# A change to a kernel

A Trainium2 kernel in raw Bass. Each change is traced through the code before it is run; then its result is given, and at the end why.

## The inputs

The reference program's inputs, by name, type and shape:

~~~text
x: float32 [8192, 128]
src: int32 [262144]
dst: int32 [262144]
edge_attr_9: float32 [262144, 9]
edge_weight: float32 [262144]
L0_gnn_W: float32 [128, 128]
L1_gnn_w0: float32 [32, 1, 32]
L1_gnn_w1: float32 [32, 1, 32]
L1_gnn_w2: float32 [32, 1, 32]
L1_gnn_w3: float32 [32, 1, 32]
L1_gnn_w4: float32 [32, 1, 32]
~~~

## The kernel

This version passes the check below. Parts that the changes do not touch are left out, as marked.

~~~python
from contextlib import ExitStack
import numpy as np
import concourse.bass as bass
from concourse import mybir
ALU = mybir.AluOpType
ACT = mybir.ActivationFunctionType
AX_X = mybir.AxisListType.X
F32 = mybir.dt.float32
BF16 = mybir.dt.bfloat16
I32 = mybir.dt.int32
P = 128
D = 128
MUL = 32
NA = 9
ROW_TILES = 16
HALF_TILES = 8
QUAD_TILES = 4
# ... lines 18 to 22 left out
BANK = 512
# ... lines 24 to 27 left out
GROUP = 8
# ... lines 29 to 35 left out
RING = 12
HALVES = 2
STAGED = 4
AHEAD = 4
SUMMED0 = 9
REST = P // 3
# ... lines 42 to 48 left out
MERGED = 4
QUADS = P // MERGED
TURNS = 3
PLACED = {j * GROUP + i: kind for j, picked in enumerate(PICKED) for kind, _, i in picked}
PART_OF = {j * GROUP + i: part for j, picked in enumerate(PICKED) for _, part, i in picked}
UNPICKED = [k for k in range(QUADS) if k not in PART_OF.values()]
PART_OF.update(zip([c for c in range(QUADS) if c not in PART_OF], UNPICKED))
BLOCK_LIST = [(c, k) for c in sorted(PLACED) for k in BLOCKS[PLACED[c]]]
REST_LIST = [(c, r) for c in sorted(PLACED) for r in range(RESTS_OF[PLACED[c]])]
BLOCK_SLOTS = 24
NEAR0 = 10
WIN = 16
# ... lines 61 to 66 stand in the diff
C_IDENT = 0
C_COEF = C_IDENT + P
C_IOTA = C_COEF + 4 * NA
C_TURN = C_IOTA + WIN0
# ... lines 71 to 76 left out
C_WANTED = C_PLACE + 5
C_BEGUN = C_WANTED + 5
# ... lines 79 to 91 left out
def constants(n_nodes):
# ... lines 93 to 107 left out
    c[:, C_IOTA:C_IOTA + WIN0] = np.arange(WIN0)
    lane = np.arange(P)
    row = np.array([PART_OF[v // MERGED] * MERGED + v % MERGED for v in lane])
    c[lane, C_TURN + row] = 1.0
    c[lane ^ 1, C_SWAP + lane] = 1.0
    c[lane ^ 2, C_SWAP2 + lane] = 1.0
    c[:, C_ROW] = row
    c[:, C_SIGN] = 1.0 - 2.0 * (lane % 2)
# ... lines 116 to 122 stand in the diff
        c[:, C_WANTED + k] = k * P + lane - CENTER
    for r in range(2):
        begin = 2 * P + r * REST
        c[:, C_PLACE + 3 + r] = np.where(spare, begin + lane % REST, begin)
        c[:, C_WANTED + 3 + r] = np.where(spare, begin + lane % REST - CENTER, -1000)
# ... lines 128 to 133 left out
def gnn_kernel(nc, x, src, dst, attr, weight, w_lin, w_tp, consts, out, tables, x1):
    g = Shared()
    g.N = x.shape[0]
    g.E = src.shape[0]
    g.RN = g.E // ROW_EDGES
    g.TN = g.E // P
    g.SRC_PASSES = -(-g.N // WIN0)
    g.PASSES1 = g.N // WIN + 1
    g.NB = g.N // (BATCH * P)
    assert g.RN == P and 2 <= g.NB <= 16 and g.NB % 2 == 0
    assert g.E == P * ROW_EDGES and g.N % 1024 == 0 and g.N <= 2 ** SRC_BITS
    with ExitStack() as ctx:
        def sb(name, shape, dt):
            return ctx.enter_context(nc.sbuf_tensor(name, shape, dt))
# ... lines 148 to 154 stand in the diff
        g.n_pass = sb("n_pass", [P, 3], I32)
        g.w_t = sb("w_t", [P, D], F32)
        g.mix = sb("mix", [P, NA, D], F32)
        g.tile_start = sb("tile_start", [P, g.TN], F32)
# ... lines 159 to 161 left out
        g.row_f = sb("row_f", [P, g.RN], F32)
        with ExitStack() as mid:
            def sm(name, shape, dt):
                return mid.enter_context(nc.sbuf_tensor(name, shape, dt))
# ... lines 166 to 175 left out
    link(nc.vector.scalar_tensor_tensor(out=far, in0=a, scalar=-limit / 2.0, in1=b, op0=ALU.add, op1=ALU.subtract))
# ... lines 177 to 182 left out
def setup(nc, g, src, dst, weight, w_lin, w_tp, consts):
    RN, TN = g.RN, g.TN
    with ExitStack() as ctx:
        def sb(name, shape, dt):
            return ctx.enter_context(nc.sbuf_tensor(name, shape, dt))
        def sem(name):
            return ctx.enter_context(nc.semaphore(name))
# ... lines 190 to 210 left out
        pt = ctx.enter_context(nc.psum_tensor("pt", [P, 4, 512], F32))
# ... lines 212 to 236 left out
        def _(sp):
            sp.dma_start(g.cst[:], consts).then_inc(consts_in, 16)
# ... lines 239 to 241 left out
            for to, from_scalars, from_vectors in loads:
                sp.dma_start(to[0:MUL, :], from_scalars).then_inc(weights_in, 16)
                for i in range(3):
                    sp.dma_start(to[MUL + i:P:3, :], from_vectors).then_inc(weights_in, 16)
        @block.gpsimd
        def _(pool):
            pool.wait_ge(row_no_made, 1)
            pool.sem_inc(g.turn, 1)
            for k, (to, row) in enumerate(((rows_i[0], src), (rows_i[1], dst), (g.w_row, weight))):
                pool.indirect_dma_start(to[:], None, row.rearrange("(r c) -> r c", r=RN),
                                        bass.IndirectOffsetOnAxis(ap=row_no[:], axis=0)).then_inc(rows_in[k], 16)
        @block.vector
        def _(dve):
            steps = [0]
            def link(ins):
                steps[0] += 1
                ins.then_inc(dve_step, 1)
                dve.wait_ge(dve_step, steps[0])
            dve.wait_ge(consts_in, 32)
            nc.vector.tensor_copy(row_no[:], g.cst[:, C_ROW:C_ROW + 1]).then_inc(row_no_made, 1)
            nc.vector.tensor_copy(turn_bf[:], g.cst[:, C_TURN:C_TURN + P]).then_inc(turn_made, 1)
# ... lines 263 to 292 left out
            first = rows_f[1][0:RN, :].rearrange("r (a b e) -> r a b e", b=QUAD_TILES, e=P)[:, :, :, 0]
# ... lines 294 to 317 left out
            set_passes(nc, g, 1, WIN, g.PASSES1, some1[:])
            nc.vector.tensor_copy(g.on[:, 0:1], some[:, 0:1])
            nc.vector.tensor_scalar(g.span_from[:, 1:2], g.span_from[:, 0:1], float(CENTER), None, ALU.add)
            link(nc.vector.tensor_scalar(shown_in[:], g.cst[:, C_IDENT:C_IDENT + P:MERGED], g.span_from[:, 0:1], None,
# ... lines 322 to 328 stand in the diff
                nc.vector.tensor_scalar(g.node_f[:, c, :], pb[:, 1, 0:QUADS], g.cst[:, C_PLACE + c:C_PLACE + c + 1], None,
                                        ALU.add)
        @block.tensor
        def _(pe):
            ident = g.cst[:, C_IDENT:C_IDENT + P]
            turn = g.cst[:, C_TURN:C_TURN + P]
            pe.wait_ge(consts_in, 32)
            n = 0
            for which, q in col_groups:
# ... lines 338 to 340 left out
                for j in range(4):
                    k = 4 * q + j
                    last = nc.tensor.matmul(pt[:, n % 4, j * P:j * P + RN], rows_f[which][0:RN, k * P:(k + 1) * P],
                                            turn, start=True, stop=True)
                last.then_inc(group_done, 1)
# ... lines 346 to 348 left out
            for q in range(4):
                pe.wait_ge(group_out, n - 3)
                for j in range(4):
                    k = 4 * q + j
                    for part in range(2):
                        first = dst_parts[part][0:RN, k:k + 1].to_broadcast([RN, P])
                        last = nc.tensor.matmul(pt[:, n % 4, j * P:j * P + RN], first, turn_bf[:],
                                                start=(part == 0), stop=(part == 1))
                last.then_inc(group_done, 1)
# ... lines 358 to 370 left out
        def _(act):
            nc.scalar.memzero(g.acc[:]).then_inc(acc_zero, 1)
            cols = [g.src_col, g.dst_col]
            for n in range(n_groups):
# ... lines 375 to 382 left out
                nc.scalar.copy(o, i).then_inc(group_out, 1)
# ... lines 384 to 395 left out
def first_edges(nc, g, x, stage):
    n, RN = ROW_EDGES, g.RN
    R = ROW_TILES
    PS = g.SRC_PASSES
    L = MERGED
    GROUPS = QUADS // GROUP
    NF = [len(tiles) for tiles in FETCHED]
# ... lines 403 to 405 left out
    SHARES = BLOCK_SLOTS // STAGED
    RESTS = 3 * BATCHES - SHARES
    assert len(BLOCK_LIST) <= BLOCK_SLOTS and len(REST_LIST) <= RESTS * STAGED
    COLS = QUADS + TURNS - 1
    OFFS = P + L
    PER = L * GROUPS
    LH = L // HALVES
# ... lines 413 to 424 left out
    with ExitStack() as ctx:
        def sb(name, shape, dt):
            return ctx.enter_context(nc.sbuf_tensor(name, shape, dt))
        def sem(name):
            return ctx.enter_context(nc.semaphore(name))
# ... lines 430 to 462 left out
        feat = sb("l_feat", [P, 6 * STAGED + 3, D], F32)
        ones, minus = feat[:, 6 * STAGED, :], feat[:, 6 * STAGED + 1, 0:P // 2].bitcast(BF16)
        first, last = feat[:, 6 * STAGED + 2, 0:R], feat[:, 6 * STAGED + 2, R:2 * R]
        rows_in = [[feat[:, (3 * z + c) * STAGED:(3 * z + c + 1) * STAGED, :] for c in range(3)] for z in range(2)]
        hot_of = [buf[:, i * WIN0:(i + 1) * WIN0] for buf in (g.keys, g.w_row) for i in range(GROUP)]
        got = [ctx.enter_context(nc.psum_tensor(f"got{z}", [P, 2 * BANK], F32)) for z in range(2)]
# ... lines 469 to 488 left out
        first_turned = sem("first_turned")
# ... lines 490 to 503 left out
        feat_in = [sem(f"l_feat_in{i}") for i in range(RING)]
# ... lines 505 to 511 left out
        hot_made = sem("l0_hot_made")
        summed = sem("summed")
# ... lines 514 to 828 left out
            def link(ins):
                steps[0] += 1
                ins.then_inc(step, 1)
                dve.wait_ge(step, steps[0])
# ... lines 833 to 881 left out
            def hots(k, h, s, j):
                dve.wait_ge(staged, h * 3 + 3)
                dve.wait_ge(summed, k + (SUMMED0 - 1))
                for i in range(GROUP):
                    c = j * GROUP + i
                    made = nc.vector.tensor_scalar(hot_of[(j % 2) * GROUP + i], iota[KIND[j][i]], src_of[s % 2][:, c:c + 1],
                                                   w_of[s % 2][:, c:c + 1], ALU.is_equal, ALU.mult)
                made.then_inc(hot_made, 1)
# ... lines 890 to 985 left out
                        pool.inc_swdge_sem(some, [R * L * 16] * len(some), mode="sub")
# ... lines 987 to 989 left out
        def _(pe):
# ... lines 991 to 1048 left out
            def sums(k, h, hf, t, s, j, places):
# ... lines 1050 to 1053 left out
                for i in range(GROUP):
# ... lines 1055 to 1058 left out
                    else:
                        landing = gather_no(j) + GATHERS[j].index(i)
                        pe.wait_ge(feat_in[landing], t * (16 * LH) + ((hf * R * LH + s) * 16 + 16))
# ... lines 1062 to 1065 left out
                made.then_inc(summed, 1)
            def pe_places(t, s, j):
                cols = bass.ds(t * OFFS + (s * QUADS + j * GROUP), GROUP)
# ... lines 1069 to 1075 left out
            pe.sem_inc(g.turn, 1)
            with pe.Fori(0, n_turns) as wd:
                with pe.Fori(0, n_src) as ws:
                    w = wd * PS + ws
                    pe.wait_ge(landings_cleared, w + 1)
                    def slots(hf, t, last):
                        for s in range(LH):
                            for j in range(GROUPS):
                                k = group_no(wd, ws, hf, t, s, j)
                                places = pe_places(t, hf * LH + s, j)
# ... lines 1086 to 1094 left out
def norm_stage(nc, g, name, x_in, x_out, weights):
    NB = g.N // (BATCH * P)
    assert NB % SLOTS == 0 and NB > SLOTS
    with ExitStack() as ctx:
        def sb(n, shape, dt):
            return ctx.enter_context(nc.sbuf_tensor(f"{name}_{n}", shape, dt))
        def sem(n):
            return ctx.enter_context(nc.semaphore(f"{name}_{n}"))
# ... lines 1103 to 1113 left out
        y_made = sem("y_made")
# ... lines 1115 to 1126 left out
        def _(sp):
            sp.sem_inc(free, SLOTS)
            with sp.Fori(0, NB // SLOTS) as i:
                for s in range(SLOTS):
                    b = i * SLOTS + s
                    sp.wait_ge(free, b + 1)
                    sp.dma_start(x_t[s][:], tiles(x_in)[bass.ds(b, 1)].squeeze(0)).then_inc(loaded[s], 16)
        @block.gpsimd
        def _(pool):
            if weights is not None:
                for b in range(NB):
                    pool.wait_ge(y_made, b + 1)
                    nc.gpsimd.memset(g.acc[:, b * (BATCH * P):(b + 1) * (BATCH * P)], 0.0).then_inc(cleared, 1)
        @block.tensor
        def _(pe):
            ident = g.cst[:, C_IDENT:C_IDENT + P]
            for b in range(NB):
                pe.wait_ge(free, b + (SLOTS - 1))
                nodes = g.acc[:, b * (BATCH * P):(b + 1) * (BATCH * P)].rearrange("f (p a) -> f a p", a=BATCH)
                for a in range(BATCH):
                    to = y[:, b % 2, a * P:(a + 1) * P]
                    if weights is not None:
                        last = nc.tensor.matmul(to, nodes[:, a, :], weights, start=True, stop=True)
                    else:
                        last = nc.tensor.transpose(to, nodes[:, a, :], ident)
                last.then_inc(y_made, 1)
        @block.scalar
        def _(act):
# ... lines 1155 to 1157 left out
            def norm(b, s):
                act.wait_ge(shift_made, b + 1)
                for a in range(BATCH):
                    last = nc.scalar.activation(z[s][:, a, :], z[s][:, a, :], ACT.Identity,
                                                bias=shift[s % 2][:, a:a + 1], scale=rstd[s % 2][:, a:a + 1])
                last.then_inc(normed, 1)
            def store(b, s):
                act.wait_ge(normed, b + 1)
                act.dma_start(tiles(x_out)[bass.ds(b, 1)].squeeze(0), z[s][:]).then_inc(stored[s], 16)
# ... lines 1167 to 1184 left out
        def _(dve):
            def measure(i, s, first):
                b = i * SLOTS + s
                dve.wait_ge(y_made, b + 1)
# ... lines 1189 to 1191 left out
                nc.vector.tensor_tensor(z[s][:], x_t[s][:], y[:, s % 2, :].rearrange("p (a d) -> p a d", a=BATCH),
                                        ALU.add).then_inc(free, 1)
# ... lines 1194 to 1199 left out
                dve.sem_inc(g.turn, 1)
# ... lines 1201 to 1203 left out
                nc.vector.tensor_scalar(var[s % 2][:], mv[s % 2][:, :, 1], EPS, None, ALU.add).then_inc(var_made, 1)
            def scale(b, s, first):
# ... lines 1206 to 1210 left out
                nc.vector.scalar_tensor_tensor(shift[s % 2][:], mv[s % 2][:, :, 0], -1.0, rstd[s % 2][:],
                                               ALU.mult, ALU.mult).then_inc(shift_made, 1)
# ... lines 1213 to 1216 left out
            with dve.Fori(1, NB // SLOTS) as i:
                for s in range(SLOTS):
                    measure(i, s, False)
                    scale(i * SLOTS + (s - 1), (s - 1) % SLOTS, False)
# ... lines 1221 to 1243 stand in the diff
        x_t = [sb(f"x_t{i}", [P, BATCH, D], F32) for i in range(2)]
        z_t = [sb(f"z_t{i}", [P, BATCH, D], F32) for i in range(2)]
        x_last = sb("x_last", [P, BATCH, D], F32)
        z_last = sb("z_last", [P, BATCH, D], F32)
        stats = sb("stats", [P, BATCH, 6], F32)
        mv = sb("mv", [P, BATCH, 2], F32)
# ... lines 1250 to 1267 stand in the diff
        x_here = [sem(f"x_here{i}") for i in range(2)]
        x_last_here = sem("x_last_here")
        x_used = sem("x_used")
        y_made = sem("y_made")
# ... lines 1272 to 1282 left out
        block = ctx.enter_context(nc.Block())
# ... lines 1284 to 1286 left out
            return ap.rearrange("(b p a) d -> b p a d", p=P, a=BATCH)
        def batch_of(r):
            return r - EARLY if EARLY <= r < EARLY + NE else None
        def in_slot(w, e):
# ... lines 1291 to 1353 stand in the diff
                nc.scalar.activation(std[:], var[:], ACT.Sqrt).then_inc(std_made, 1)
                act.wait_ge(shift_made, b + 1)
                for a in range(BATCH):
                    done = nc.scalar.activation(z_t[e % 2][:, a, :], z_t[e % 2][:, a, :], ACT.Identity,
                                                bias=shift[:, a:a + 1], scale=rstd[:, a:a + 1])
                done.then_inc(normed, 1)
                act.wait_ge(normed, b + 2)
                act.dma_start(batches(out)[e], z_t[e % 2][:]).then_inc(stored[e % 2], 16)
# ... lines 1362 to 1386 stand in the diff
            for a in range(BATCH):
                done = nc.scalar.activation(z_last[:, a, :], z_last[:, a, :], ACT.Identity, bias=shift[:, a:a + 1],
                                            scale=rstd[:, a:a + 1])
            done.then_inc(last_normed, 1)
            act.wait_ge(last_normed, 1)
            act.dma_start(batches(out)[NE], z_last[:]).then_inc(last_stored, 16)
            passes_run = act.value_load(g.n_pass[0:1, 1:2], min_val=1, max_val=g.PASSES1)
            for s in range(2):
                act.wait_ge(stored[s], passes_run * ((NE + 1 - s) // 2 * 16) + 16)
            act.sem_inc(g.turn, 1)
# ... lines 1397 to 1415 stand in the diff
                cols = bass.ds(r * (R - R // Q) + h * (H - H // Q), H - H // Q)
                places = nc.values_load_multi_w_load_instructions(
                    tile_offs[0:1].rearrange("p a b -> p (a b)")[:, cols], engines=[mybir.EngineType.PE], min_val=0,
# ... lines 1419 to 1469 stand in the diff
                                    ).then_inc(last_turned, 1)
        @block.vector
        def _(dve):
            def layer1_tables(dve):
                TN, Q, R = g.TN, QUAD_TILES, ROW_TILES
                l1_steps = [0]
                def link(ins):
                    l1_steps[0] += 1
                    ins.then_inc(l1_step, 1)
                    dve.wait_ge(l1_step, l1_steps[0])
# ... lines 1480 to 1483 left out
                for wv, m0, m1 in ((g.w_vec[0], 0, 4), (g.w_vec[1], 4, NA)):
                    s4 = [P, m1 - m0, MUL, 3]
# ... lines 1486 to 1492 left out
                offq = off_f[:, 0:TN // Q].rearrange("p (a b) -> p a b", b=R // Q)
                link(nc.vector.tensor_tensor(off4[:, :, 1:Q], by4[:, :, 1:Q],
                                             by4[:, :, 0:1].to_broadcast([P, TN // Q, Q - 1]), ALU.subtract))
                nc.vector.memset(row_offs[:], 0)
                link(nc.vector.tensor_scalar(tile_offs[:], off4[:, :, 1:Q], keep, None, ALU.mult))
                link(nc.vector.tensor_tensor(offq, quad_first, quad_first[:, :, 0:1].to_broadcast([P, RN, R // Q]),
                                             ALU.subtract))
                link(nc.vector.tensor_scalar(row_offs[:, 0:RN, 1:Q], offq[:, :, 1:Q], keep, None, ALU.mult))
# ... lines 1501 to 1544 stand in the diff
                dve.wait_ge(x_here[e % 2], in_slot(w, e) * 16 + 16)
                dve.wait_ge(stored[e % 2], in_slot(w, e) * 16 + 16)
                nc.vector.tensor_tensor(z_t[e % 2][:], x_t[e % 2][:], y[:].rearrange("p (a d) -> p a d", a=BATCH),
                                        ALU.add).then_inc(x_used, 1)
                dve.wait_ge(x_used, b + 3)
# ... lines 1550 to 1552 left out
                dve.sem_inc(g.turn, 1)
# ... lines 1554 to 1556 left out
                nc.vector.tensor_scalar(var[:], mv[:, :, 1], EPS, None, ALU.add).then_inc(var_made, 1)
                dve.wait_ge(std_made, b + 1)
                dve.wait_ge(normed, b + 1)
                nc.vector.reciprocal(rstd[:], std[:]).then_inc(rstd_made, 1)
                dve.wait_ge(rstd_made, b + 1)
                nc.vector.scalar_tensor_tensor(shift[:], mv[:, :, 0], -1.0, rstd[:], ALU.mult,
# ... lines 1563 to 1600 stand in the diff
            dve.wait_ge(x_last_here, 16)
            for a in range(BATCH):
                dve.wait_ge(last_turned, a + 1)
                nc.vector.tensor_tensor(z_last[:, a, :], x_last[:, a, :], quad[:, a, 0:P], ALU.add).then_inc(last_step, 1)
# ... lines 1605 to 1611 left out
            nc.vector.tensor_scalar(var[:], mv[:, :, 1], EPS, None, ALU.add).then_inc(last_step, 1)
# ... lines 1613 to 1615 left out
            nc.vector.scalar_tensor_tensor(shift[:], mv[:, :, 0], -1.0, rstd[:], ALU.mult,
                                           ALU.mult).then_inc(last_step, 1)
# ... lines 1618 to 1634 left out
~~~

## The check

Each version is built for the chip and then run in the instruction-level simulator with its race detector on. The run must end, and the outputs must be finite and agree with the reference within bounds. A version can fail by a data race, a semaphore race, a deadlock, NaN or inf, wrong values, a read of memory that it has not written, or a refusal by the build. The simulator fills memory that was never written with NaN and refuses most reads of bytes that still belong to an earlier tile.

## Change 1, to the kernel above

~~~diff
--- before.py
+++ after.py
@@ -61,6 +61,9 @@
 QUAD_WIN = 56
 GROUP_WIN = 192
 ROW_SLOTS = 2
+OCTET = 8
+TURN_ROW = 4
+START_LAG = 3
 BATCH = 4
 SLOTS = 4
 SPREAD_AT = 4096
@@ -116,7 +119,7 @@
     c[:, C_FLIP] = np.array([1.0, -1.0, -1.0, 1.0])[lane % MERGED]
     n_batches = n_nodes // (BATCH * P)
     done = row - (P - n_batches)
-    c[:, C_BEGUN] = np.where(done >= 0, BATCH * P * np.minimum(done + 1, n_batches - 1), 0)
+    c[:, C_BEGUN] = np.where(done >= 0, BATCH * P * np.minimum(done // 2 * 2 + 2, n_batches - 1), 0)
     spare = lane < 3 * REST
     for k in range(3):
         c[:, C_PLACE + k] = k * P + lane
@@ -148,7 +151,7 @@
         g.turn = ctx.enter_context(nc.semaphore("turn"))
         g.cst = sb("cst", [P, C_ALL], F32)
         g.acc = sb("acc", [P, g.N + BANK], F32)
-        g.src_col = sb("src_col", [P, g.TN + ROW_SLOTS * ROW_TILES], F32)
+        g.src_col = sb("src_col", [P, g.TN + OCTET * ROW_TILES], F32)
         g.dst_col = sb("dst_col", [P, g.TN], F32)
         g.keep = sb("keep", [P, 2], F32)
         g.jump = sb("jump", [P, 2], F32)
@@ -322,7 +325,7 @@
                                          ALU.mult))
             dve.sem_inc(firsts_made, 1)
             dve.wait_ge(group_out, len(col_groups))
-            nc.vector.tensor_copy(g.src_col[:, TN:TN + ROW_SLOTS * ROW_TILES], g.src_col[:, 0:ROW_SLOTS * ROW_TILES])
+            nc.vector.tensor_copy(g.src_col[:, TN:TN + OCTET * ROW_TILES], g.src_col[:, 0:OCTET * ROW_TILES])
             dve.wait_ge(weights_in, 16 * 12)
             dve.wait_ge(firsts_shown, 1)
             for c in range(5):
@@ -1221,23 +1224,25 @@
             scale(NB - 1, SLOTS - 1, False)
 def layer1(nc, g, x1, attr, out):
     RN, TN = g.RN, g.TN
-    H, Q, R = HALF_TILES, QUAD_TILES, ROW_TILES
+    H, Q, R, S, O = HALF_TILES, QUAD_TILES, ROW_TILES, ROW_SLOTS, OCTET
+    OCTETS = RN // O
+    PAIRS = RN // 2
     with ExitStack() as ctx:
         def sb(name, shape, dt):
             return ctx.enter_context(nc.sbuf_tensor(name, shape, dt))
         def sem(name):
             return ctx.enter_context(nc.semaphore(name))
-        zero_bf = sb("zero_bf", [P, NA * QUAD_WIN], BF16)
         off_f = sb("off_f", [P, TN], F32)
         tile_offs = sb("tile_offs", [P, TN // Q, Q - 1], I32)
-        row_offs = sb("row_offs", [P, RN + 1, Q], I32)
-        ids = [[sb(f"ids{z}_{h}", [P, H], I32) for h in range(2)] for z in range(ROW_SLOTS)]
-        feat = [sb(f"feat{z}", [P, R, D], F32) for z in range(ROW_SLOTS)]
-        attr_in = [sb(f"attr_in{z}", [R, P * NA], F32) for z in range(2)]
-        hot = sb("hot", [P, H, WIN], F32)
-        attr_hot = [sb(f"attr_hot{h}", [P, H, NA, WIN], F32) for h in range(2)]
-        group = [sb(f"group{z}", [P, NA, GROUP_WIN], F32) for z in range(2)]
-        quad = ctx.enter_context(nc.psum_tensor("quad", [P, Q, 512], F32))
+        row_offs = sb("row_offs", [P, RN + START_LAG, Q], I32)
+        ids = [sb(f"ids{b}", [P, O // 2 * R], I32) for b in range(2)]
+        feat = [sb(f"feat{z}", [P, R, D], F32) for z in range(S)]
+        attr_in = sb("attr_in", [O * R, P * NA], F32)
+        attr_e = sb("attr_e", [P, NA, O * R], F32)
+        hot = sb("hot", [P, R, WIN], F32)
+        attr_hot = [sb(f"attr_hot{z}", [P, R, NA, WIN], F32) for z in range(2)]
+        group = [sb(f"group{z}", [P, NA, 2, GROUP_WIN], F32) for z in range(2)]
+        quad = ctx.enter_context(nc.psum_tensor("quad", [P, R // Q, 512], F32))
         attr_t = ctx.enter_context(nc.psum_tensor("attr_t", [P, 2, 512], F32))
         mixed = ctx.enter_context(nc.psum_tensor("mixed", [P, 512], F32))
         y = ctx.enter_context(nc.psum_tensor("y", [P, BATCH * P], F32))
@@ -1250,18 +1255,24 @@
         var, std, rstd, shift = [sb(name, [P, BATCH], F32) for name in ("var", "std", "rstd", "shift")]
         NE = g.NB - 1
         EARLY = RN - g.NB
-        zero_made = sem("zero_made")
+        assert EARLY % O == 0 and O % S == 0 and O == 8
+        LOOPED = EARLY // O
+        attr_parts = [(attr_t[:, 0, 0:4 * P], range(0, 4)), (attr_t[:, 1, 0:4 * P], range(4, 8)),
+                      (mixed[:, 2 * GROUP_WIN:2 * GROUP_WIN + P], range(8, NA))]
         move_step = sem("move_step")
         l1_step = sem("l1_step")
         ids_made = sem("ids_made")
-        feat_in = [[sem(f"feat_in{z}_{q}") for q in range(R // Q)] for z in range(ROW_SLOTS)]
-        attr_here = [sem(f"attr_here{z}") for z in range(2)]
-        first_turned = sem("first_turned")
+        feat_in = [[sem(f"feat_in{z}_{h}") for h in range(2)] for z in range(S)]
+        attr_here = sem("attr_here")
+        attr_turned = sem("attr_turned")
+        attr_out = sem("attr_out")
         half_summed = sem("half_summed")
+        quad_zero = sem("quad_zero")
         hot_step = sem("hot_step")
         hot_made = sem("hot_made")
         quad_added = sem("quad_added")
         group_zero = sem("group_zero")
+        pair_mixed = sem("pair_mixed")
         acc_added = sem("acc_added")
         loads_ended = sem("loads_ended")
         landings_cleared = sem("feat_cleared")
@@ -1291,63 +1302,72 @@
             return w * ((NE + 1 - e % 2) // 2) + e // 2
         def passes(eng):
             return eng.Fori(0, eng.value_load(g.n_pass[0:1, 1:2], min_val=1, max_val=g.PASSES1))
-        SUMMED = 2 * RN + 1
-        def pass_begun(w):
-            return w * SUMMED + 2 * ROW_SLOTS
-        def all_mixed(w):
-            return pass_begun(w) + SUMMED
         def summed(w, r, h):
-            return w * SUMMED + r * 2 + (h + 1 + 2 * ROW_SLOTS)
+            return w * (2 * RN) + r * 2 + (h + 1 + 2 * S)
         @block.sync
         def _(sp):
-            attr_rows = attr.rearrange("(r t e) m -> r t (e m)", t=R, e=P)
-            def load_attr(row, z):
-                sp.dma_start(attr_in[z][:], attr_rows[bass.ds(row, 1)].squeeze(0)).then_inc(attr_here[z], 16)
-            load_attr(0, 0)
-            sp.wait_ge(first_turned, 1)
+            octets = attr.rearrange("(o p e) m -> o p (e m)", p=O * R, e=P)
+            def load_attr(o):
+                sp.dma_start(attr_in[:], octets[bass.ds(o, 1)].squeeze(0)).then_inc(attr_here, 16)
+            load_attr(0)
+            sp.wait_ge(attr_turned, 1)
+            load_attr(1)
             def load_x(w, e):
                 sp.wait_ge(x_used, w * NE + max(e + 1, 2))
                 sp.dma_start(x_t[e % 2][:], batches(x1)[e]).then_inc(x_here[e % 2], 16)
             sp.dma_start(x_last[:], batches(x1)[NE]).then_inc(x_last_here, 16)
             with passes(sp) as w:
-                with sp.Fori(0, EARLY // 2) as i:
-                    for z in range(2):
-                        sp.wait_ge(half_summed, summed(w, i * 2, z * 2 - 4))
-                        load_attr(i * 2 + (z + 1), 1 - z)
+                with sp.Fori(0, LOOPED) as o:
+                    sp.wait_ge(attr_turned, w * OCTETS + o + 2)
+                    load_attr(o + 2)
                 load_x(w, 0)
                 for r in range(EARLY, RN):
-                    sp.wait_ge(half_summed, summed(w, r - 2, 0))
-                    load_attr((r + 1) % RN, (r + 1) % 2)
+                    if r % O == TURN_ROW + 1:
+                        sp.wait_ge(attr_turned, w * OCTETS + (r // O + 2))
+                        load_attr((r // O + 2) % OCTETS)
                     if r + 1 - EARLY < NE:
                         load_x(w, r + 1 - EARLY)
             n_loads = sp.value_load(g.n_pass[0:1, 1:2], min_val=1, max_val=g.PASSES1)
-            for z in range(2):
-                sp.wait_ge(attr_here[z], n_loads * (8 * RN) + 16 * (1 - z))
+            sp.wait_ge(attr_here, n_loads * (16 * OCTETS) + 32)
             sp.sem_inc(loads_ended, 1)
         @block.gpsimd
         def _(pool):
             with passes(pool) as w:
-                with pool.Fori(0, RN // ROW_SLOTS) as i:
-                    for z in range(ROW_SLOTS):
+                with pool.Fori(0, OCTETS) as o:
+                    for j in range(O):
+                        z = j % S
+                        if j % (O // 2) == 0:
+                            pool.wait_ge(ids_made, w * (2 * OCTETS) + o * 2 + (j // (O // 2) + 1))
                         for h in range(2):
-                            pool.wait_ge(ids_made, w * (RN * 2) + i * (2 * ROW_SLOTS) + (z * 2 + h + 1))
-                            pool.wait_ge(half_summed, summed(w, i * ROW_SLOTS, (z - ROW_SLOTS) * 2 + h))
+                            pool.wait_ge(half_summed, summed(w, o * O, (j - S) * 2 + h))
                             pool.sem_inc(g.turn, 1)
                             for t in range(h * H, h * H + H):
+                                c = j % (O // 2) * R + t
                                 pool.indirect_dma_start(
                                     feat[z][:, t, :], None, x1,
-                                    bass.IndirectOffsetOnAxis(ap=ids[z][h][:, t % H:t % H + 1], axis=0),
-                                ).then_inc(feat_in[z][t // Q], 16)
-                for z in range(ROW_SLOTS):
-                    for q in range(R // Q):
-                        pool.wait_ge(feat_in[z][q], 16 * Q * (RN // ROW_SLOTS))
-                pool.wait_ge(half_summed, all_mixed(w))
+                                    bass.IndirectOffsetOnAxis(ap=ids[j // (O // 2)][:, c:c + 1], axis=0),
+                                ).then_inc(feat_in[z][h], 16)
+                for z in range(S):
+                    for h in range(2):
+                        pool.wait_ge(feat_in[z][h], 16 * H * (RN // S))
+                pool.wait_ge(half_summed, summed(w, RN - 1, 1))
                 pool.sem_inc(g.turn, 1)
-                pool.inc_swdge_sem(sum(feat_in, []), [16 * Q * (RN // ROW_SLOTS)] * (ROW_SLOTS * R // Q), mode="sub")
+                pool.inc_swdge_sem(sum(feat_in, []), [16 * H * (RN // S)] * (2 * S), mode="sub")
                 pool.sem_inc(landings_cleared, 1)
             pool.sem_inc(g.turn, 1)
         @block.scalar
         def _(act):
+            def clear_half(h):
+                nc.scalar.memzero(quad[:, 2 * h:2 * h + 2, 0:NA * QUAD_WIN]).then_inc(quad_zero, 1)
+            def clear_group(n):
+                nc.scalar.memzero(group[n % 2][:]).then_inc(group_zero, 1)
+            def copy_ids(b, col):
+                nc.scalar.copy(ids[b][:], g.src_col[:, bass.ds(col, O // 2 * R)]).then_inc(ids_made, 1)
+            def copy_attr():
+                for n, (part, ms) in enumerate(attr_parts):
+                    to = attr_e[:, ms.start:ms.stop, :].rearrange("p m t -> p (m t)")
+                    done = nc.scalar.copy(to, part)
+                done.then_inc(attr_out, 1)
             def normalize(w, e):
                 b = w * NE + e
                 act.wait_ge(var_made, b + 1)
@@ -1362,25 +1382,44 @@
             act.sem_inc(normed, 1)
             for s in range(2):
                 act.sem_inc(stored[s], 16)
-            for z in range(ROW_SLOTS):
-                for h in range(2):
-                    cols = z * R + h * H
-                    nc.scalar.copy(ids[z][h][:], g.src_col[:, cols:cols + H]).then_inc(ids_made, 1)
+            for b in range(2):
+                copy_ids(b, b * (O // 2 * R))
+            for h in range(2):
+                clear_half(h)
+            for n in range(2):
+                clear_group(n)
+            act.wait_ge(attr_turned, 1)
+            copy_attr()
             with passes(act) as w:
-                def clear_and_copy(r, z, e=None):
-                    act.wait_ge(half_summed, summed(w, r, -2))
-                    nc.scalar.memzero(group[z][:]).then_inc(group_zero, 1)
-                    for h in range(2):
-                        act.wait_ge(half_summed, summed(w, r, h))
-                        nc.scalar.copy(ids[z][h][:], g.src_col[:, bass.ds(r * R + (ROW_SLOTS * R + h * H), H)]
-                                       ).then_inc(ids_made, 1)
-                        if h == 0 and e is not None:
-                            normalize(w, e)
-                with act.Fori(0, EARLY // 2) as i:
-                    for z in range(2):
-                        clear_and_copy(i * 2 + z, z)
+                def row(o, j, first=False, e=None):
+                    r = o * O + j
+                    u = w * RN + r
+                    if j % 2 == 1 and not (first and j == 1):
+                        act.wait_ge(pair_mixed, w * PAIRS + o * (O // 2) + (j - 3) // 2 + 1)
+                        clear_group((j - 3) // 2)
+                    act.wait_ge(quad_added, u * 4 + 2)
+                    clear_half(0)
+                    if e is not None:
+                        normalize(w, e)
+                    act.wait_ge(quad_added, u * 4 + 4)
+                    clear_half(1)
+                    if j % (O // 2) == O // 2 - 1:
+                        act.wait_ge(half_summed, summed(w, r, 1))
+                        b = j // (O // 2)
+                        copy_ids(b, o * (O * R) + (O + b * (O // 2)) * R)
+                    if j == TURN_ROW + 1:
+                        act.wait_ge(attr_turned, w * OCTETS + o + 2)
+                        act.wait_ge(hot_made, u + (O - 1 - j) + 2)
+                        copy_attr()
+                for j in range(O):
+                    row(0, j, first=True)
+                with act.Fori(1, LOOPED) as o:
+                    for j in range(O):
+                        row(o, j)
                 for r in range(EARLY, RN):
-                    clear_and_copy(r, r % 2, batch_of(r))
+                    row(r // O, r % O, e=batch_of(r))
+                act.wait_ge(pair_mixed, w * PAIRS + PAIRS)
+                clear_group(PAIRS - 1)
             act.wait_ge(last_step, LAST_VAR)
             nc.scalar.activation(std[:], var[:], ACT.Sqrt).then_inc(last_step, 1)
             act.wait_ge(last_step, LAST_SHIFT)
@@ -1397,19 +1436,21 @@
             act.wait_ge(last_stored, 16)
         @block.tensor
         def _(pe):
-            pe.sem_inc(half_summed, 2 * ROW_SLOTS)
+            pe.sem_inc(half_summed, 2 * S)
             pe.sem_inc(landings_cleared, 1)
-            pe.sem_inc(quad_added, R // Q)
             pe.sem_inc(acc_added, 2)
-            def turn_attr(v, v_half, z):
-                pe.wait_ge(attr_here[z], v_half * 16 + 16)
-                pe.wait_ge(hot_made, v * 2 + 1)
+            def turn_attr(v):
+                pe.wait_ge(attr_here, v * 16 + 16)
+                pe.wait_ge(attr_out, v)
                 pe.sem_inc(g.turn, 1)
-                edges = attr_in[z][:].rearrange("t (e m) -> t e m", m=NA)
-                for m in range(NA):
-                    last = nc.tensor.transpose(attr_t[:, z, m * R:(m + 1) * R], edges[:, :, m],
-                                               g.cst[0:R, C_IDENT:C_IDENT + R])
-                return last
+                turn_parts()
+            def turn_parts():
+                edges = attr_in[:].rearrange("t (e m) -> t e m", m=NA)
+                for part, ms in attr_parts:
+                    for m in ms:
+                        last = nc.tensor.transpose(part[:, (m - ms.start) * P:(m - ms.start + 1) * P], edges[:, :, m],
+                                                   g.cst[:, C_IDENT:C_IDENT + P])
+                last.then_inc(attr_turned, 1)
             def nodes_of(b):
                 return g.acc[:, b * (BATCH * P):(b + 1) * (BATCH * P)].rearrange("f (p a) -> f a p", a=BATCH)
             def tile_places(r, h):
@@ -1419,51 +1460,69 @@
                     max_val=QUAD_WIN - WIN,
                     skip_runtime_bounds_check_because="offsets are set to zero where one lies past the window")[1]
                 return [0, *places[0:Q - 1], 0, *places[Q - 1:]]
-            turn_attr(0, 0, 0).then_inc(first_turned, 1)
-            pe.wait_ge(zero_made, 1)
+            def half_row(w, r, h, z, n_fill):
+                u = w * RN + r
+                places = tile_places(r, h)
+                pe.wait_ge(quad_zero, u * 2 + (h + 1))
+                if h == 0:
+                    pe.wait_ge(hot_made, u + 2)
+                pe.wait_ge(feat_in[z % S][h], n_fill * (16 * H) + 16 * H)
+                pe.sem_inc(g.turn, 1)
+                for t in range(h * H, h * H + H):
+                    bank = quad[:, t // Q, 0:NA * QUAD_WIN].rearrange("p (m n) -> p m n", m=NA)
+                    last = nc.tensor.matmul(bank[:, :, bass.ds(places[t % H], WIN)], feat[z % S][:, t, :],
+                                            attr_hot[z % 2][:, t, :, :], start=False, stop=(t % Q == Q - 1),
+                                            skip_group_check=True)
+                last.then_inc(half_summed, 1)
+            def mix(n, side):
+                pe.wait_ge(quad_added, n * 8 + 8)
+                pe.wait_ge(acc_added, n * 2 + 2)
+                pe.sem_inc(g.turn, 1)
+                to = mixed[:, 0:2 * GROUP_WIN].rearrange("p (a n) -> p a n", a=2)
+                for m in range(NA):
+                    last = nc.tensor.matmul(to, g.mix[:, m, :], group[side][:, m, :, :], start=(m == 0),
+                                            stop=(m == NA - 1))
+                last.then_inc(pair_mixed, 1)
+            def turn_nodes(w, u, e):
+                pe.wait_ge(acc_added, u + 2 - e % 2)
+                pe.wait_ge(x_used, w * NE + e + 2)
+                pe.sem_inc(g.turn, 1)
+                for a in range(BATCH):
+                    last = nc.tensor.transpose(y[:, a * P:(a + 1) * P], nodes_of(e)[:, a, :],
+                                               g.cst[:, C_IDENT:C_IDENT + P])
+                last.then_inc(y_made, 1)
+            pe.wait_ge(attr_here, 16)
+            turn_parts()
             with passes(pe) as w:
-                def row(r, half_r, z, v_half, e=None):
-                    u = w * RN + r
-                    turn_attr(u + 1, v_half, 1 - z)
+                def row(o, j, first=False):
+                    r = o * O + j
+                    n_fill = o * (O // S) + j // S
                     for h in range(2):
-                        places = tile_places(r, h)
-                        for q in (2 * h, 2 * h + 1):
-                            pe.wait_ge(quad_added, u * 4 + q + 1)
-                            nc.tensor.matmul(quad[:, q, 0:NA * QUAD_WIN], zero_bf[0:1, 0:P], zero_bf[0:1, :],
-                                             start=True, stop=False, skip_group_check=True)
-                            if q % 2 == 0:
-                                pe.wait_ge(hot_made, u * 2 + (h + 4))
-                            bank = quad[:, q, 0:NA * QUAD_WIN].rearrange("p (m n) -> p m n", m=NA)
-                            pe.wait_ge(feat_in[z][q], half_r * (16 * Q) + 16 * Q)
-                            for t in range(Q * q, Q * q + Q):
-                                last = nc.tensor.matmul(bank[:, :, bass.ds(places[t % H], WIN)], feat[z][:, t, :],
-                                                        attr_hot[h][:, t % H, :, :], start=False,
-                                                        stop=(t % Q == Q - 1), skip_group_check=True)
-                        last.then_inc(half_summed, 1)
-                        if h == 0 and e is not None:
-                            pe.wait_ge(acc_added, u + 2)
-                            pe.wait_ge(x_used, w * NE + e + 2)
-                            pe.sem_inc(g.turn, 1)
-                            for a in range(BATCH):
-                                last = nc.tensor.transpose(y[:, a * P:(a + 1) * P], nodes_of(e)[:, a, :],
-                                                           g.cst[:, C_IDENT:C_IDENT + P])
-                            last.then_inc(y_made, 1)
-                    pe.wait_ge(quad_added, u * 4 + 8)
-                    pe.wait_ge(acc_added, u + 2)
-                    for m in range(NA):
-                        last = nc.tensor.matmul(mixed[:, 0:GROUP_WIN], g.mix[:, m, :], group[z][:, m, :],
-                                                start=(m == 0), stop=(m == NA - 1))
-                    return last
+                        half_row(w, r, h, j, n_fill)
+                    if j % 2 == 0 and not (first and j == 0):
+                        mix(w * PAIRS + o * (O // 2) + (j - 2) // 2, (j - 2) // 2 % 2)
+                    if j == TURN_ROW:
+                        turn_attr(w * OCTETS + o + 1)
                 pe.wait_ge(landings_cleared, w + 1)
                 pe.sem_inc(g.turn, 1)
-                with pe.Fori(0, EARLY // 2) as i:
-                    for z in range(2):
-                        row(i * 2 + z, i, z, w * (RN // 2) + i + z)
+                for j in range(O):
+                    row(0, j, first=True)
+                with pe.Fori(1, LOOPED) as o:
+                    for j in range(O):
+                        row(o, j)
+                mix(w * PAIRS + (EARLY // 2 - 1), (EARLY // 2 - 1) % 2)
                 for r in range(EARLY, RN):
-                    last_mixed = row(r, r // 2, r % 2, w * (RN // 2) + (r // 2 + r % 2), batch_of(r))
-                last_mixed.then_inc(half_summed, 1)
+                    half_row(w, r, 0, r, r // S)
+                    if batch_of(r) is not None:
+                        turn_nodes(w, w * RN + r, batch_of(r))
+                    half_row(w, r, 1, r, r // S)
+                    if r % 2 == 1:
+                        mix(w * PAIRS + r // 2, r // 2 % 2)
+                    if r % O == TURN_ROW:
+                        turn_attr(w * OCTETS + (r // O + 1))
             passes_run = pe.value_load(g.n_pass[0:1, 1:2], min_val=1, max_val=g.PASSES1)
             pe.wait_ge(acc_added, passes_run * RN + 2)
+            pe.wait_ge(quad_zero, passes_run * (2 * RN) + 2)
             pe.sem_inc(g.turn, 1)
             for a in range(BATCH):
                 nc.tensor.transpose(quad[:, a, 0:P], nodes_of(NE)[:, a, :], g.cst[:, C_IDENT:C_IDENT + P]
@@ -1501,44 +1560,45 @@
                 link(nc.vector.tensor_scalar(off_f[:], starts, keep, None, ALU.mult))
                 nc.vector.tensor_tensor(g.dst_rel[:], g.dst_col[:], off_f[:], ALU.subtract)
                 link(nc.vector.tensor_copy(g.row_f[:], off_f[:].rearrange("p (a b) -> p a b", b=R)[:, :, 0]))
-                link(nc.vector.tensor_copy(row_offs[:, 1:RN + 1, 0], g.row_f[:]))
+                link(nc.vector.tensor_copy(row_offs[:, START_LAG:RN + START_LAG, 0], g.row_f[:]))
             layer1_tables(dve)
-            nc.vector.memset(zero_bf[:], 0.0).then_inc(zero_made, 1)
-            dve.sem_inc(hot_made, 3)
-            def hots(u, r, h, z, ready):
-                cols = bass.ds(r * R + h * H, H)
-                s3, s4 = [P, H, WIN], [P, H, NA, WIN]
-                by_tile = attr_t[:, z, 0:NA * R].rearrange("p (m t) -> p t m", m=NA)
-                dve.wait_ge(hot_made, u * 2 + (h + 3))
+            dve.sem_inc(hot_made, 1)
+            def hots(u, r, j, z):
+                cols = bass.ds(r * R, R)
+                s3, s4 = [P, R, WIN], [P, R, NA, WIN]
+                by_tile = attr_e[:, :, j * R:(j + 1) * R].rearrange("p m t -> p t m")
+                dve.wait_ge(hot_made, u + 1)
                 nc.vector.tensor_tensor(hot[:], g.cst[:, C_IOTA:C_IOTA + WIN].unsqueeze(1).to_broadcast(s3),
                                         g.dst_rel[:, cols].unsqueeze(2).to_broadcast(s3),
                                         ALU.is_equal).then_inc(hot_step, 1)
-                dve.wait_ge(hot_step, u * 2 + (h + 1))
-                dve.wait_ge(half_summed, ready)
-                nc.vector.tensor_tensor(attr_hot[h][:], hot[:].unsqueeze(2).to_broadcast(s4),
-                                        by_tile[:, h * H:h * H + H, :].unsqueeze(3).to_broadcast(s4),
-                                        ALU.mult).then_inc(hot_made, 1)
-            def row_places(r):
-                start, *quads = nc.values_load_multi_w_load_instructions(
-                    row_offs[0:1].rearrange("p a b -> p (a b)")[:, bass.ds(r * Q, Q)],
+                dve.wait_ge(hot_step, u + 1)
+                nc.vector.tensor_tensor(attr_hot[z][:], hot[:].unsqueeze(2).to_broadcast(s4),
+                                        by_tile.unsqueeze(3).to_broadcast(s4), ALU.mult).then_inc(hot_made, 1)
+            def load_places(first, n):
+                return nc.values_load_multi_w_load_instructions(
+                    row_offs[0:1].rearrange("p a b -> p (a b)")[:, bass.ds(first, n)],
                     engines=[mybir.EngineType.DVE], min_val=0, max_val=g.N,
                     skip_runtime_bounds_check_because="offsets are set to zero where one lies past the window")[1]
-                return start, [0] + [off.with_bounds(min_val=0, max_val=GROUP_WIN - QUAD_WIN) for off in quads]
-            def add_quads(w, r, z, h, offs):
+            def quad_places(offs):
+                return [0] + [off.with_bounds(min_val=0, max_val=GROUP_WIN - QUAD_WIN) for off in offs]
+            def add_quads(w, r, n, side, half, h, offs):
                 u = w * RN + r
                 dve.wait_ge(half_summed, summed(w, r, h))
                 for q in range(2 * h, 2 * h + 2):
                     if q:
-                        dve.wait_ge(quad_added, u * 4 + (q + 4))
-                    else:
-                        dve.wait_ge(group_zero, u + 1)
-                    to = group[z][:, :, bass.ds(offs[q], QUAD_WIN)]
+                        dve.wait_ge(quad_added, u * 4 + q)
+                    elif half == 0:
+                        dve.wait_ge(group_zero, n + 1)
+                    to = group[side][:, :, half, bass.ds(offs[q], QUAD_WIN)]
                     nc.vector.tensor_tensor(to, to, quad[:, q, 0:NA * QUAD_WIN].rearrange("p (m n) -> p m n", m=NA),
                                             ALU.add).then_inc(quad_added, 1)
-            def add_row(u, at):
-                dve.wait_ge(acc_added, u + 2)
-                to = g.acc[:, bass.ds(at, GROUP_WIN)]
-                nc.vector.tensor_tensor(to, to, mixed[:, 0:GROUP_WIN], ALU.add).then_inc(acc_added, 1)
+            def add_pair(n, starts):
+                dve.wait_ge(pair_mixed, n + 1)
+                for half, at in enumerate(starts):
+                    dve.wait_ge(acc_added, n * 2 + (half + 2))
+                    to = g.acc[:, bass.ds(at, GROUP_WIN)]
+                    nc.vector.tensor_tensor(to, to, mixed[:, half * GROUP_WIN:(half + 1) * GROUP_WIN],
+                                            ALU.add).then_inc(acc_added, 1)
             def measure(w, e):
                 b = w * NE + e
                 dve.wait_ge(y_made, b + 1)
@@ -1563,38 +1623,53 @@
                                                ALU.mult).then_inc(shift_made, 1)
             dve.sem_inc(x_used, 2)
             with passes(dve) as w:
-                def row(i, z, first=False, last=False):
-                    r = i * 2 + z
-                    u = w * RN + r
-                    start_before, offs = row_places(r)
-                    add_quads(w, r, z, 0, offs)
-                    if not first:
-                        add_row(u - 1, start_before)
-                    if not last:
-                        hots(u + 1, r + 1, 0, 1 - z, summed(w, r, 0))
-                    if isinstance(r, int) and batch_of(r) is not None:
+                def next_hots(o, j):
+                    if (j + 2) % O == 0:
+                        dve.wait_ge(attr_out, w * OCTETS + o + 2)
+                    r = o * O + (j + 2)
+                    hots(w * RN + r, r, (j + 2) % O, j % 2)
+                def row(o, j, first=False):
+                    r = o * O + j
+                    n = w * PAIRS + o * (O // 2) + j // 2
+                    if j % 2 == 0 or first and j == 1:
+                        starts, offs = [], load_places(r * Q + 1, Q - 1)
+                    else:
+                        begin, *offs, end = load_places(r * Q, Q + 1)
+                        starts = [begin, end]
+                    offs = quad_places(offs)
+                    add_quads(w, r, n, j // 2 % 2, j % 2, 0, offs)
+                    if starts:
+                        add_pair(n - 1, starts)
+                    add_quads(w, r, n, j // 2 % 2, j % 2, 1, offs)
+                    next_hots(o, j)
+                def end_pair(n, r):
+                    begin, *_, end = load_places((r + START_LAG) * Q, Q + 1)
+                    add_pair(n, [begin, end])
+                dve.wait_ge(attr_out, w * OCTETS + 1)
+                for r in range(2):
+                    hots(w * RN + r, r, r, r)
+                for j in range(O):
+                    row(0, j, first=True)
+                with dve.Fori(1, LOOPED) as o:
+                    for j in range(O):
+                        row(o, j)
+                end_pair(w * PAIRS + (EARLY // 2 - 1), EARLY - 2)
+                for r in range(EARLY, RN):
+                    n = w * PAIRS + r // 2
+                    offs = quad_places(load_places(r * Q + 1, Q - 1))
+                    add_quads(w, r, n, r // 2 % 2, r % 2, 0, offs)
+                    if batch_of(r) is not None:
                         measure(w, batch_of(r))
-                    add_quads(w, r, z, 1, offs)
-                    if not last:
-                        hots(u + 1, r + 1, 1, 1 - z, summed(w, r, 1))
-                dve.wait_ge(first_turned, 1)
-                hots(w * RN, 0, 0, 0, pass_begun(w))
-                hots(w * RN, 0, 1, 0, pass_begun(w))
-                row(0, 0, first=True)
-                row(0, 1)
-                with dve.Fori(1, EARLY // 2) as i:
-                    row(i, 0)
-                    row(i, 1)
-                for r in range(EARLY, RN):
-                    row(r // 2, r % 2, last=(r == RN - 1))
+                    add_quads(w, r, n, r // 2 % 2, r % 2, 1, offs)
+                    if r + 2 < RN:
+                        next_hots(r // O, r % O)
+                    if r % 2 == 1:
+                        end_pair(n, r - 1)
                 jump = g.jump[:, 1:2]
                 nc.vector.tensor_scalar(g.dst_rel[:], g.dst_rel[:], jump, None, ALU.subtract).then_inc(move_step, 1)
                 nc.vector.tensor_scalar(g.row_f[:], g.row_f[:], jump, None, ALU.add).then_inc(move_step, 1)
-                last_start = dve.value_load(row_offs[0:1, RN, 0:1], min_val=0, max_val=g.N)
-                dve.wait_ge(half_summed, all_mixed(w))
-                add_row(w * RN + RN - 1, last_start)
                 dve.wait_ge(move_step, w * 3 + 2)
-                nc.vector.tensor_copy(row_offs[:, 1:RN + 1, 0], g.row_f[:]).then_inc(move_step, 1)
+                nc.vector.tensor_copy(row_offs[:, START_LAG:RN + START_LAG, 0], g.row_f[:]).then_inc(move_step, 1)
                 dve.wait_ge(move_step, w * 3 + 3)
                 dve.wait_ge(normed, w * NE + (NE + 1))
                 dve.sem_inc(g.turn, 1)
~~~

### Trace

1. Hunks in order.
- Constants: `OCTET = 8`, `TURN_ROW = 4`, `START_LAG = 3`; `C_BEGUN` is rounded to pairs.
- `g.src_col` gets 128 spare columns, and setup copies 128.
- layer1 buffers: `zero_bf` goes; `row_offs`, `ids`, `attr_in`, `hot`, `attr_hot`, `group` are reshaped; `attr_e` is new.
- `attr_parts` puts the ninth attribute in `mixed[:, 384:512]`.
- Semaphores: `feat_in` per half, `attr_here` single; new `attr_turned`, `attr_out`, `quad_zero`, `pair_mixed`.
- SP loads octets, Pool gathers by half row, and ACT clears `quad` and `group` and copies ids and attributes.
- PE turns octets and mixes pairs; DVE makes hots two rows ahead and adds pairs.

2. Shapes. `RN = 128`, `TN = 2048`, so `OCTETS = 16` and `PAIRS = 64`. The new assert `EARLY % O == 0` leaves NB = 8 or 16. With NB = 16, EARLY = 112 and LOOPED = 14. SP's loop loads `o + 2` up to 15, and the tail loads `(r // O + 2) % OCTETS` = 0 and 1. NB = 8 would give index 16, past the end.

3. Attribute loads. The first two loads are separated by `sp.wait_ge(attr_turned, 1)`. `turn_attr(v)` waits `attr_here >= v*16+16`, and each reload waits `attr_turned >= w*16+o+2`. A pass makes 14+2 loads; the ending value is `n_loads*256+32`, counting the two initial loads. Only one load is ever in flight on the semaphore.

4. Ids and gathers. Two initial copies serve octet 0. Rows j = 3 and 7 of octet o copy for octet o+1 after `summed(w, r, 1)`, so the old ids have been consumed. For o = 15 and b = 1 the columns are 1920+192 = 2112 to 2176, exactly `TN+128`. `half_summed` starts at 4, and Pool's wait for row j lands on row j-2, same half. Each `feat_in` gains 128 per fill; PE waits `n_fill*128+128`. The last fill gives 8192, which is the amount subtracted after `summed(w, 127, 1)`; PE's next pass waits on `landings_cleared`. No stale wait remains.

5. `quad` without a start flag. ACT writes zeros first, and half (u,h) waits `quad_zero >= 2u+h+1`: row 0 needs 1 and 2, row 6 needs 13 and 14, row 127 of pass 0 needs 255 and 256. By the Trainium skill's PSUM page, a matmul without `first_mm` overwrites where the bit is clear and adds where it is set. Over zeros both agree, and overlapping tile windows then add. `clear_half(0)` waits `u*4+2`, so ACT writes banks 0 and 1 while DVE may read 2 and 3. Final transposes wait for all clears.

6. Groups. Pairs 0 and 1 use the initial clears. Row 3 waits `pair_mixed >= 1`, clears side 0, and pair 2 waits `group_zero >= 3`. In the loop at j = 1, `(j-3)//2 = -1` selects side 1 and pair `4o-1`. There are 63 clears in the rows plus one at the end, 64 per pass. No cycle: pair 0 is mixed after PE row 2, needing only ACT row 1's clears.

7. Row starts. `row_offs[r,0]` holds the start of row r-3. Odd row r loads index r and r+1, giving rows r-3 and r-2, the preceding pair. `end_pair(n, 126)` reads indices 516 to 520 of 524. These fit; 516 and 520 are written by the START_LAG copy, and 517 to 519 by the `memset` of `row_offs`.

8. Hots. `hots(u+2)` overwrites `attr_hot[j%2]` after `add_quads(...,1)` waited for row u's second half. Row 8's hots wait `attr_out`; `copy_attr` at j = 5 waits `hot_made >= u+4`, the hots of row 7. Thus `attr_e` is neither overwritten early nor read early.

9. Node turning. At e = 4, PE waits `acc_added >= u+2`, so rows before u are added. At odd e, `u+1` covers rows before u-1, and the rounded C_BEGUN sends rows e-1 and e to starts at least `(e+1)*512`. Later adds miss the batch being transposed.

10. Does sharing bank `mixed` collide between PE transposes and DVE? In the loop, mix of pair 1 precedes `turn_attr` at row 4. DVE reads that mix in row 5 after waiting `summed(w, 5, 0)`, which PE reaches after the transposes; matmuls complete in program order. In the tail at EARLY+4, `turn_nodes` waits `acc_added >= u+2` before `turn_attr`. Closed on both paths.

11. Does the same bank collide between ACT and PE? ACT at j = 5 issues `copy_attr()`, whose last part reads `mixed[:, 384:512]`. PE, after the row-6 halves, runs `mix`, writing `mixed[:, 0:384]`. Its waits are `quad_added >= n*8+8` and `acc_added >= n*2+2`; row 6 waits `quad_zero` from row 5's `clear_half` calls, both issued before `copy_attr`. `hot_made` is needed only through row 6, whose hots were made in DVE row 4. Nothing on PE waits `attr_out` before this mix: its next such wait is the next `turn_attr`.

12. The tail is tighter. At r = 117, PE runs `half_row(...,1)` and at once `mix` of pair 58, released when row 117's four quads are added. ACT is released by the same quads, then waits for the hots of row 119, with 16*9*16 = 2304 elements per partition, and copies 512, 512 and 128 columns. The mix is nine fp32 matmuls of 384 columns, so the read and the writes can easily overlap. DVE's `end_pair` reading the bank after `pair_mixed` has no order with ACT's copy either.

13. Is disjointness of columns enough? The PSUM page in the Trainium skill says no: two engines on one bank and quadrant collide even at disjoint columns, reads against reads included. Every partition quadrant is used here. The values would otherwise be right, as the bytes differ and the fp32 transposes do not accumulate with the mix.

14. Operands and space. The mix output is 384 fp32 columns, 1536 bytes. PSUM is 4+2+1+1 = 8 banks, exactly full. SBUF grows by some 23 KiB (`group` 13824 and `attr_hot` 9216 bytes being most), but the global total includes omitted allocations and cannot be formed.

15. Weighing. The counts, windows and lifetimes close. The unordered bank sharing between ACT's `copy_attr` and PE's `mix` has no closing line and is met in the first octet. The NB = 8 bound and the unseen SBUF total rank lower. The forecast is a PSUM bank conflict reported as a data race, with doubt over whether disjoint columns are flagged.

Verdict before the run: it fails with a data race (chance of passing: 42 in 100).

### Result

The version read memory that it had not written, or went out of bounds.

~~~text
RuntimeError: Attempt to read data for sbuf tensor tile_offs (id: 96) accessed memory that's potentially conflicting with
  - norm0_z0 (line 1103, 
~~~

## Trying a fix

The cut message reports a read of `tile_offs` (id 96) on bytes still belonging to `norm0_z0`; line 1103 is that older tensor's. The index reaches only 127*12 + 6 + 6 = 1536, so this is an early read. Formerly `pe.wait_ge(zero_made, 1)` put PE behind `layer1_tables`. The change deletes it: `landings_cleared` is raised by PE itself, and `tile_places` loads before `half_row` waits on `hot_made`. PE must wait for the `dve.sem_inc(hot_made, 1)` after the tables. Once before the passes suffices, since `tile_offs` stays constant; this also covers `g.mix`, likely built there. Another missing order is step 11's: `mix` can write bank `mixed` while ACT's `copy_attr` reads it. Waits on `attr_out` before the two mixes following that copy mend it.

~~~diff
--- before.py
+++ after.py
@@ -1494,4 +1494,5 @@
             pe.wait_ge(attr_here, 16)
             turn_parts()
+            pe.wait_ge(hot_made, 1)
             with passes(pe) as w:
                 def row(o, j, first=False):
@@ -1500,4 +1501,6 @@
                     for h in range(2):
                         half_row(w, r, h, j, n_fill)
+                    if j == TURN_ROW + 2:
+                        pe.wait_ge(attr_out, w * OCTETS + o + 2)
                     if j % 2 == 0 and not (first and j == 0):
                         mix(w * PAIRS + o * (O // 2) + (j - 2) // 2, (j - 2) // 2 % 2)
@@ -1518,4 +1521,6 @@
                     half_row(w, r, 1, r, r // S)
                     if r % 2 == 1:
+                        if r % O == TURN_ROW + 1:
+                            pe.wait_ge(attr_out, w * OCTETS + (r // O + 2))
                         mix(w * PAIRS + r // 2, r // 2 % 2)
                     if r % O == TURN_ROW:
~~~

PE's first table load now follows the increment after `layer1_tables`. Each later `hot_made` increment follows a DVE wait that counted it, so the new wait races with none. The `attr_out` waits close no cycle: ACT's copy needs the turned octet and row 7's hots, which DVE makes in row 5 before needing that pair's mix. Remaining risks are a fault that the early stop hid, the zeroed `quad` without a start flag, and left-out lines; passing is more likely than not. Chance of passing: 77 in 100.

The patched version passed the check.

The run confirms that PE's table load needed to come after `layer1_tables`, and the wait on `hot_made` cures it; the patched version was not run on a chip. The two `attr_out` waits give up the overlap of `copy_attr` with `mix`, and no run tested them alone. That `g.mix` is built in the tables was a guess at left-out lines.

## Why change 1 failed

The deciding rule comes from the Trainium skill's overview: engines synchronize only through semaphores. Before the change, the `zero_made` increment stood after `layer1_tables(dve)`, so the wait named for the zero operand also published the offset table. After it, `quad_zero` and `hot_made` are waited on only once `tile_places` has loaded, and `attr_here` comes from SP, which says nothing of DVE's writes.

A chip could be harmed too: where PE loads first, stale norm data would become matmul column offsets, with the runtime bounds check skipped.

The trace in hindsight. Step 5 quoted `quad_zero >= 2u+h+1` as what a half row waits for, but passed over the line before it, `places = tile_places(r, h)`. Step 1 noted that `zero_bf` goes, yet no step listed `pe.wait_ge(zero_made, 1)` or asked what else it ordered. Step 7 checked who writes `row_offs` and never asked the same of `tile_offs` on PE. The removed wait, its increment just below `layer1_tables(dve)`, and the late `hot_made` wait were all printed.

Steps 11 to 13 raised a second hazard: ACT reading `mixed[:, 384:512]` beside PE writes to that bank. The Trainium skill's PSUM page supports the concern, but the failing run stopped on the table read and did not show it. The patched version orders the two as well, so its pass does not tell whether the check would have flagged them.

Step 15's statement that the counts, windows and lifetimes close was false, since the table's write was not ordered before its first load, and the forecast of a data race in PSUM named the wrong fault.

To carry over. When a wait is removed, as here with the buffer that it announced, list every later access on the waiting engine, register loads included, that relied on work the producer did before that increment. Check that each is still ordered after that work, directly or through another engine, at the access itself and not only at a later instruction.
